# A change to a kernel

A Trainium2 kernel in raw Bass. Each change is traced through the code before it is run; then its result is given, and at the end why.

## The inputs

From the reference program:

~~~python
kernel_name = 'mk_vit_tower_d1_tok_img768_r4_102d1b'
~~~

The reference program's inputs, by name, type and shape:

~~~text
x: float32 [8, 3, 64, 64]
L0_tok_W0: float32 [64, 48]
L0_tok_b0: float32 [64]
L0_tok_W1: float32 [64, 192]
L0_tok_b1: float32 [64]
L0_tok_W2: float32 [64, 768]
L0_tok_b2: float32 [64]
L0_tok_Wf: float32 [192, 192]
L0_tok_bf: float32 [192]
L0_tok_idx0: int32 [4096]
L0_tok_idx1: int32 [1024]
L0_tok_idx2: int32 [256]
L0_attn_w_qkv: float32 [576, 192]
L0_attn_b_qkv: float32 [576]
L0_attn_w_out: float32 [192, 192]
L0_attn_b_out: float32 [192]
L0_ffn_W1: float32 [768, 192]
L0_ffn_b1: float32 [768]
L0_ffn_W2: float32 [192, 768]
L0_ffn_b2: float32 [192]
L0_ffn_s_gelu: float32 []
L0_ffn_s_out: float32 []
~~~

## The kernel

This version passes the check below. Parts that the changes do not touch are left out, as marked.

~~~python
from contextlib import ExitStack
import concourse.bass as bass
import numpy as np
from concourse import mybir
F32 = mybir.dt.float32
F32R = mybir.dt.float32r
BF16 = mybir.dt.bfloat16
U32 = mybir.dt.uint32
I32 = mybir.dt.int32
ALU = mybir.AluOpType
ACT = mybir.ActivationFunctionType
AX = mybir.AxisListType
P = 128
B, CH, IMG = 8, 3, 64
PRE = (1, 2, 4)
GP = 16
E = 64
D = 3 * E
N = IMG * IMG // GP
HALVES = N // P
TILES = B * HALVES
HEADS, DH = 12, 16
PAIRS = HEADS // 2
HID = 768
FT = HID // P
QUAD = 4
CHUNK = QUAD * P
QTOK = QUAD * N
EPS = 1e-5
RSQRT_BITS = float(0x5F3759DF)
MAGIC = 1.5 * 2.0**23
NEG_CLIP, POS_CLIP = -128.0, 127.0
# ... lines 33 to 37 left out
W_START, W_COPY, W_GATHER, W_NORM, W_LEAD = 16, 3, 8, 20, 2
PAIR_AT = {(0, g, p): (p, 32 * g) for g in range(3) for p in range(2)}
PAIR_AT.update({(1, 0, p): (p, 96) for p in range(2)})
PAIR_AT.update({(1, g, p): (2, 64 * (g - 1) + 32 * p) for g in (1, 2) for p in range(2)})
QK_ORDER = np.zeros(2 * D, np.int64)
for (_qk, _g, _p), (_m, _r) in PAIR_AT.items():
    QK_ORDER[P * _m + _r:P * _m + _r + 32] = _qk * D + 64 * _g + 32 * _p + np.arange(32)
def vit_layer(nc, a, out):
    with ExitStack() as ctx:
        top = [-(-nc.sbuf_base // 64) * 64]
        def bytes_of(shape, dt):
            return -(-int(np.prod(shape[1:])) * (2 if dt == BF16 else 4) // 64) * 64
        def sb(name, shape, dt=F32):
            t = nc.alloc_sbuf_tensor_at(name, shape, dt, offset=top[0])
            top[0] += bytes_of(shape, dt)
            return t
        def region(*sets):
            start, ends = top[0], []
            made = []
            for tensors in sets:
                top[0] = start
                made.append([sb(*t) for t in tensors])
                ends.append(top[0])
            top[0] = max(ends)
            return made
        ident = sb("ident", [P, P])
        hid = sb("hid", [P, TILES, D])
        V = sb("V", [P, TILES, 2 * D])
        XA = sb("XA", [P, 2, CHUNK], F32R)
        XB = sb("XB", [P, 2, CHUNK], F32R)
        XD = sb("XD", [P, 2, CHUNK], F32R)
# ... lines 69 to 75 left out
        w2q = sb("w2q", [P, FT, D], BF16)
        wo = sb("wo", [P, 2, D])
        bqk = sb("bqk", [P, 3])
        bv = sb("bv", [P, D])
        bo = sb("bo", [P, D])
        b1 = sb("b1", [P, FT])
        b2 = sb("b2", [P, D])
        scal = sb("scal", [P, 16])
        S_GELU, S_OUT, I_GELU, I_OUT, MAX1, SC1, SC2, C2, INV1, INV2 = 0, 1, 2, 3, 4, 6, 7, 8, 9, 10
        stats = sb("stats", [P, 2, B, 6])
        mv = sb("mv", [P, 2, B, 2])
        ve = sb("ve", [P, 2, B])
        rstd = sb("rstd", [P, 2, B])
        half_bits = sb("half_bits", [P, B], I32)
        newton = sb("newton", [P, B])
# ... lines 91 to 94 left out
        rawmax = sb("rawmax", [P, 2])
# ... lines 96 to 98 left out
        small = sb("small", [2, 4])
        ones = sb("ones", [2, P])
        busy = sb("busy", [P, CHUNK], BF16)
        aux = sb("aux", [2 * 32, N])
        NB = 6
# ... lines 104 to 125 left out
        ps = ctx.enter_context(nc.psum_tensor("ps", [P, 8, 512], F32))
        def sem(name):
            return ctx.enter_context(nc.semaphore(name))
        full = [sem(f"bank{i}_full") for i in range(8)]
        freed = [sem(f"bank{i}_freed") for i in range(8)]
        uses, count = {}, [0] * 8
        def plan(bank, *stage):
            count[bank] += 1
            uses[stage] = (bank, count[bank])
        def claim(*stage):
            bank, n = uses[stage]
            if n > 1:
                nc.tensor.wait_ge(freed[bank], n - 1)
            return ps[:, bank, :]
        def filled(ins, *stage):
            ins.then_inc(full[uses[stage][0]], 1)
        def take(eng, *stage):
            bank, n = uses[stage]
            eng.wait_ge(full[bank], n)
            return ps[:, bank, :]
        def free(ins, *stage):
            ins.then_inc(freed[uses[stage][0]], 1)
        def read(eng, *stage):
            bank, n = uses[stage]
            eng.wait_ge(freed[bank], n)
# ... lines 151 to 157 left out
        plan(2, "z2")
        for i in range(2):
            plan(3 + i, "t1", i)
        plan(0, "maxT")
        for i in range(4):
            plan((5, 6, 3, 4)[i], "z1", i)
        plan(1, "maxB")
        CH4 = [(h, q) for h in range(HALVES) for q in range(B // QUAD)]
        def plan_embedding(h):
            for q in range(2):
                plan(q, "t0", h, q)
                plan(2, "h", h, q, 0)
                plan(3, "h", h, q, 1)
        def plan_projection(h, q):
            plan(4, "xA", h, q)
            plan(5, "xD", h, q)
            for m in range(3):
                plan((6, 0, 1)[m], "qk", h, q, m)
            for i in range(2):
                plan(2 + i, "v", h, q, i)
        plan_embedding(0)
        plan_projection(0, 0)
        plan_embedding(1)
        for c in range(1, 4):
            plan_projection(*CH4[c])
# ... lines 183 to 193 left out
        loaded = {n: sem("ld_" + n) for n in (
            "idx2", "idx1", "idx0", "ident", "ffnw", "tokw", "wf", "tokb", "bf", "interp", "qkvw",
            "bqk", "bv", "bo", "b1", "b2", "scal", "wo", "aux")}
# ... lines 197 to 201 left out
        v_ones = sem("v_ones")
        dchain = sem("vector_chain")
        absmax = sem("absmax")
        blb_ready = sem("blb_ready")
        w_scaled = sem("w_scaled")
        w_split = sem("w_split")
        scales_ready = sem("scales_ready")
        w_rounded, w_clipped = sem("ffn_weights_rounded"), sem("ffn_weights_clipped")
        quantised = sem("quantised")
        xn_ready = sem("xn_ready")
# ... lines 212 to 226 left out
        NST = 24
        STEPS = [(q, g, i) for q in range(2) for g in range(3) for i in range(QUAD)]
        LEAD = 3
        PV_LAG = LEAD + 1
        N_LAG = PV_LAG + 1
        LATE = {4 * q + i: (14 + 3 * i, 12 * 2 + 1 + i)[q] for q in range(2) for i in range(QUAD)}
        late_T = {T: img for img, T in LATE.items()}
        LAST_T = max(late_T) + 2
        six, seven = {}, {}
        for T in range(LAST_T):
# ... lines 237 to 248 left out
        def _(sp):
            def load(name, dst, src):
                sp.dma_start(dst, src).then_inc(loaded[name], 16)
            load("idx2", idx2[:], a["idx2"])
            load("wf", wfT[:], a["wfT"].rearrange("(l e) o -> e l o", l=3))
            load("tokw", tw2[:], a["tw2"])
            load("tokw", tw1[:], a["tw1"])
            load("idx1", idx1[:], a["idx1"])
            load("tokw", tw0[:], a["tw0"])
            load("tokb", bl[:], a["bl"])
            load("ident", ident[:], a["ident"])
            load("bf", bf[:], a["bf"])
            load("idx0", idx0[:], a["idx0"])
            for h in range(HALVES):
# ... lines 263 to 265 left out
            load("qkvw", rawD[0:E, :], a["wqkvT"][P:D, :])
            load("qkvw", rawD[E:P, :], a["wqkvT"][P:D, :])
            load("bqk", bqk[:], a["bqk"])
            load("bv", bv[:], a["bv"].to_broadcast([P, D]))
            load("bo", bo[:], a["bo"].to_broadcast([P, D]))
            load("b1", b1[:], a["b1"])
            load("b2", b2[:], a["b2"].to_broadcast([P, D]))
# ... lines 273 to 305 left out
            def send(k, moves):
                for pairs, dst, src in moves:
                    sp.dma_start(dst, src).then_inc(slot_in[k % 3], 16)
# ... lines 309 to 345 left out
        def _(pool):
# ... lines 347 to 355 left out
            for h in range(HALVES):
                for g in range(GP):
                    nc.gpsimd.indirect_dma_start(G0t[:, h, g, :], None, a["x0"],
                                                 bass.IndirectOffsetOnAxis(idx0[:, h * GP + g:h * GP + g + 1], 0)
                                                 ).then_inc(got0[h], 16)
            pool.wait_ge(scales_ready, 1)
            for u, k in ((u1A, INV1), (u1D, INV1), (u2, INV2)):
                nc.gpsimd.tensor_scalar(u[:], u[:], scal[:, k:k + 1], MAGIC, ALU.mult, ALU.add).then_inc(w_rounded, 1)
            pool.wait_ge(loaded["bo"], 16)
            for c in range(4):
                pool.wait_ge(xn_ready, 4 * (c + 1))
                h, q = CH4[c]
                tiles = hid[:, (q * QUAD * 2 + h):(q * QUAD * 2 + h + 7):2, :]
                nc.gpsimd.tensor_tensor(tiles, tiles, bo[:].unsqueeze(1).to_broadcast([P, QUAD, D]),
                                        ALU.add).then_inc(biased, 1)
            for s in range(NST):
                pool.wait_ge(a_used, 4 * (s + 1))
# ... lines 373 to 379 left out
            def scale_y(c):
                for i in range(2):
                    read(pool, "down", c, i)
                    y = yb[:, (2 * c + i) % 4]
                    nc.gpsimd.tensor_scalar(y, y, scal[:, I_OUT:I_OUT + 1], MAGIC, ALU.mult, ALU.add).then_inc(y_scaled, 1)
            def add_residual(c):
                for i in range(2):
                    n = 2 * c + i
                    pool.wait_ge(y_rounded, n + 1)
                    t = 4 * c + 2 * i
                    nc.gpsimd.tensor_tensor(yb[:, n % 4], yb[:, n % 4], hid[:, t:t + 2, :], ALU.add).then_inc(y_ready, 1)
# ... lines 391 to 406 left out
        def _(pe):
            mm = nc.tensor.matmul
            def keep_clock(n):
                for _ in range(n):
                    mm(ps[:, 7, :], busy[:, 0:P], busy[:], start=True, stop=True)
# ... lines 412 to 457 left out
                    b = 4 * i + j
                    last = nc.tensor.transpose(o[0:K1, j * P:(j + 1) * P], G1r[:, b * K1:(b + 1) * K1], ident[:])
                filled(last, "t1", i)
            pe.wait_ge(absmax, 1)
            o = claim("maxT")
            filled(nc.tensor.transpose(o[0:2, 0:P], rawmax[:], ident[:]), "maxT")
            read(pe, "w1f")
            keep_clock(W_COPY)
            for i in range(2):
# ... lines 467 to 472 left out
                        last = mm(o[0:N1, j * D:(j + 1) * D], t1T[:, b, k * N1:(k + 1) * N1], w1f[:, k, :],
                                  start=(k == 0), stop=(k == G1 - 1))
                filled(last, "z1", i)
            read(pe, "maxT")
            o = claim("maxB")
            filled(mm(o[:, 0:2], ones[:], small[:, 2:4], start=True, stop=True), "maxB")
            def features(stage, c, src, n):
                pe.wait_ge(xn_ready, n)
                oA = claim(stage + "A", *c)
                for j in range(4):
                    last = nc.tensor.transpose(oA[:, j * P:(j + 1) * P], src[:, j, 0:P], ident[:])
                filled(last, stage + "A", *c)
                oD = claim(stage + "D", *c)
                for j in range(4):
                    last = nc.tensor.transpose(oD[0:E, j * P:(j + 1) * P], src[:, j, P:D], ident[:])
                filled(last, stage + "D", *c)
            def embedding(h):
                if h == 0:
                    keep_clock(W_GATHER)
                pe.wait_ge(by_image, 3 + h)
                for q in range(2):
                    o = claim("t0", h, q)
                    for j in range(4):
                        b = 4 * q + j
                        last = nc.tensor.transpose(o[0:F0, j * P:(j + 1) * P], G0r[:, h, b, :], ident[:])
                    filled(last, "t0", h, q)
                if h == 0:
                    pe.wait_ge(z2_moved, 16 * B)
                    pe.wait_ge(loaded["interp"], 64)
                    read(pe, "w0f")
                    for i in range(4):
                        read(pe, "z1", i)
                for q in range(2):
                    read(pe, "t0", h, q)
                    for i in range(2):
                        o = claim("h", h, q, i)
                        for j in range(2):
                            b = 4 * q + 2 * i + j
                            last = mm(o[:, j * D:(j + 1) * D], L[:, h, b, :], R[:, b, :], start=True, stop=True)
                        filled(last, "h", h, q, i)
            def projection(c):
                h, q = CH4[c]
                x = c % 2
                if c == 0:
                    pe.wait_ge(w_split, 4)
                    keep_clock(W_COPY)
                read(pe, "xA", h, q)
                read(pe, "xD", h, q)
                for m in range(3):
                    o = claim("qk", h, q, m)
                    w = slice(m * P, (m + 1) * P)
                    mm(o, whA[:, w], XA[:, x], start=True, stop=False)
                    mm(o, whA[:, w], XB[:, x], start=False, stop=False)
                    mm(o, wlA[:, w], XA[:, x], start=False, stop=False)
                    mm(o, whD[:, w], XD[:, x], start=False, stop=False)
                    filled(mm(o, wlD[:, w], XD[0:E, x], start=False, stop=True), "qk", h, q, m)
                    if m == 1 and c == 2:
                        x_features(3)
                w = slice(2 * D, 3 * D)
                for i in range(2):
                    o = claim("v", h, q, i)
                    for j in range(2):
                        t = slice((2 * i + j) * P, (2 * i + j + 1) * P)
                        oj = o[:, j * D:(j + 1) * D]
                        mm(oj, XA[:, x, t], whA[:, w], start=True, stop=False)
                        mm(oj, XB[:, x, t], whA[:, w], start=False, stop=False)
                        mm(oj, XA[:, x, t], wlA[:, w], start=False, stop=False)
                        mm(oj, XD[:, x, t], whD[:, w], start=False, stop=False)
                        last = mm(oj, XD[0:E, x, t], wlD[:, w], start=False, stop=True)
                    filled(last, "v", h, q, i)
            def x_features(c):
                features("x", CH4[c], xn[:, c % 2], 4 * (c + 1))
            embedding(0)
            keep_clock(W_NORM)
            x_features(0)
            projection(0)
            x_features(1)
# ... lines 550 to 653 left out
            def down(c):
                pe.wait_ge(hq_ready, FT * (c + 1))
                for i in range(2):
                    o = claim("down", c, i)
                    for j in range(2):
                        t = slice((2 * i + j) * P, (2 * i + j + 1) * P)
                        for f in range(FT):
                            last = mm(o[:, j * D:(j + 1) * D], qg[:, c % 2, f, t], w2q[:, f, :],
                                      start=(f == 0), stop=(f == FT - 1))
                    filled(last, "down", c, i)
# ... lines 664 to 680 left out
        def _(act):
# ... lines 682 to 708 left out
            def hi_parts(stage, c, x):
                i = take(act, stage + "A", *c)
                copy(XA[:, x], i).then_inc(hi_ready, 1)
                i = take(act, stage + "D", *c)
                copy(XD[0:E, x], i[0:E, :]).then_inc(hi_ready, 1)
            def embedding(h):
                for q in range(2):
                    i = take(act, "t0", h, q)
                    free(copy(L[N1:N1 + F0, h, 4 * q:4 * q + 4, :], i[0:F0, :].rearrange("p (b n) -> p b n", b=4)),
                         "t0", h, q)
                for q in range(2):
                    for n in range(2):
                        i = take(act, "h", h, q, n)
                        t = 2 * (4 * q + 2 * n) + h
                        free(copy(hid[:, t:t + 3:2, :], i[:, 0:2 * D].rearrange("p (b d) -> p b d", b=2)),
                             "h", h, q, n)
            def projection(c):
                h, q = CH4[c]
                act.wait_ge(w_scaled, 2)
                for m in range(3):
                    i = take(act, "qk", h, q, m)
                    dst = HL[:, m, 0, :].rearrange("p (b h n) -> p b h n", b=B, h=HALVES)[:, 4 * q:4 * q + 4, h, :]
                    nc.scalar.activation(dst, i.rearrange("p (b n) -> p b n", b=4), ACT.Identity,
                                         bias=bqk[:, m:m + 1]).then_inc(hi_ready, 1)
            def x_hi(c):
                if c >= 2:
                    take(act, "v", *CH4[c - 2], 1)
                hi_parts("x", CH4[c], c % 2)
            embedding(0)
            x_hi(0)
            projection(0)
            x_hi(1)
            embedding(1)
            for n, (u, w) in enumerate(((u1A, w1A), (u1D, w1D), (u2, w2q))):
                act.wait_ge(w_clipped, n + 1)
                nc.scalar.activation(w[:], u[:], ACT.Copy, bias=-MAGIC).then_inc(quantised, 1)
            projection(1)
            for c in range(2, 4):
                x_hi(c)
                projection(c)
            for T in range(LAST_T):
                s = T - LEAD
                for p in range(2):
                    if 0 <= s < NST:
# ... lines 753 to 774 left out
            def y_hi(c):
                if c >= 2:
                    take(act, "up", c - 2, FT - 1)
                hi_parts("y", (c,), c % 2)
            def integers(n):
                c, f = divmod(n, FT)
                act.wait_ge(clipped, n + 1)
                if c >= 2 and f == 0:
                    take(act, "down", c - 2, 1)
                nc.scalar.activation(qg[:, c % 2, f, :], rnd[:, n % NB, :], ACT.Copy, bias=-MAGIC).then_inc(hq_ready, 1)
            y_hi(0)
            act.wait_ge(loaded["b1"], 16)
            Q_LAG = 3
# ... lines 788 to 802 left out
        def _(dve):
            v = nc.vector
            chain = [0]
            def link(ins):
                ins.then_inc(dchain, 1)
                chain[0] += 1
                dve.wait_ge(dchain, chain[0])
# ... lines 810 to 823 left out
            i = take(dve, "t2", 1)
            free(v.tensor_copy(t2T[:, :, 4:8, :].rearrange("p k b n -> p b k n"),
                               i[0:K2, :].rearrange("p (b k n) -> p b k n", b=4, k=G2)), "t2", 1)
            read(dve, "bias")
            i = take(dve, "z2")
            free(v.tensor_tensor(z2[:], i[:, 0:D], ctot[:], ALU.add), "z2")
            for j in range(L1):
                dve.wait_ge(got1[j], 16)
            v.tensor_copy(G1r.rearrange("p (b j f) -> p b j f", b=B, j=L1),
                          G1t[:].rearrange("p j (b f) -> p b j f", b=B)).then_inc(by_image, 1)
            i = take(dve, "t1", 1)
            free(v.tensor_copy(t1T[:, 4:8, :], i[0:K1, :].rearrange("p (b n) -> p b n", b=4)), "t1", 1)
            dve.wait_ge(loaded["ffnw"], 64)
            v.tensor_reduce(newton[:, 0:1], u1A[:], axis=AX.X, op=ALU.max, apply_absolute_value=True)
            v.tensor_reduce(newton[:, 1:2], u1D[:], axis=AX.X, op=ALU.max, apply_absolute_value=True)
            link(v.tensor_reduce(rawmax[:, 1:2], u2[:], axis=AX.XY, op=ALU.max, apply_absolute_value=True))
            v.tensor_tensor(rawmax[:, 0:1], newton[:, 0:1], newton[:, 1:2], ALU.max).then_inc(absmax, 1)
            i = take(dve, "maxT")
            dve.wait_ge(loaded["ident"], 16)
            link(v.tensor_reduce(small[:, 0:1], i[0:2, 0:P], axis=AX.X, op=ALU.max))
            free(v.tensor_scalar(small[:, 2:4], ident[0:2, 0:2], small[:, 0:1], None, ALU.mult), "maxT")
            dve.wait_ge(loaded["qkvw"], 48)
            for raw in (rawA, rawD):
                wq = raw[:, 0:2 * P].rearrange("p (m r) -> p m r", m=2)[:, :, 0:96]
                ins = v.tensor_scalar(wq, wq, DH ** -0.5, None, ALU.mult)
            ins.then_inc(w_scaled, 1)
            dve.wait_ge(loaded["bqk"], 16)
            v.tensor_scalar(bqk[0:96, 0:2], bqk[0:96, 0:2], DH ** -0.5, None, ALU.mult).then_inc(w_scaled, 1)
            for n in (1, 3):
                i = take(dve, "z1", n)
                free(v.tensor_copy(R[0:N1, 2 * n:2 * n + 2, :], i[0:N1, 0:2 * D].rearrange("p (b d) -> p b d", b=2)),
                     "z1", n)
            i = take(dve, "maxB")
            free(v.tensor_copy(scal[:, MAX1:MAX1 + 2], i[:, 0:2]), "maxB")
            dve.wait_ge(w_split, 2)
            dve.wait_ge(w_scaled, 1)
            v.tensor_tensor(wlA[:], rawA[:], whA[:].bitcast(F32), ALU.subtract).then_inc(w_split, 1)
            v.tensor_tensor(wlD[:], rawD[0:E, :], whD[0:E, :].bitcast(F32), ALU.subtract).then_inc(w_split, 1)
            dve.wait_ge(loaded["scal"], 32)
            link(v.reciprocal(scal[:, I_GELU:I_OUT + 1], scal[:, S_GELU:S_OUT + 1]))
            read(dve, "maxB")
            link(v.tensor_scalar(scal[:, SC1:SC2 + 1], scal[:, MAX1:MAX1 + 2], 1.0 / 127.0, None, ALU.mult))
            v.tensor_tensor(scal[:, C2:C2 + 1], scal[:, S_GELU:S_GELU + 1], scal[:, SC2:SC2 + 1], ALU.mult)
            v.reciprocal(scal[:, INV1:INV2 + 1], scal[:, SC1:SC2 + 1]).then_inc(scales_ready, 1)
            def clip_weights():
                for n, u in enumerate((u1A, u1D, u2)):
                    dve.wait_ge(w_rounded, n + 1)
                    v.tensor_scalar(u[:], u[:], MAGIC - 127.0, MAGIC + 127.0, ALU.max, ALU.min).then_inc(w_clipped, 1)
            def moments(n, tiles, k0=0, k1=B):
                x = n % 2
                for k in range(k0, k1):
                    ins = v.bn_stats(stats[:, x, k, :], hid[:, tiles[k], :])
                link(ins)
                for k in range(k0, k1):
                    ins = v.bn_aggr(mv[:, x, k, :], stats[:, x, k, :])
                link(ins)
            def inverse_roots(n):
                x = n % 2
                r = rstd[:, x]
                link(v.tensor_scalar(ve[:, x], mv[:, x, :, 1], EPS, None, ALU.add))
                link(v.tensor_scalar(half_bits[:], ve[:, x].bitcast(I32), 1, None, ALU.logical_shift_right))
                link(v.tensor_scalar(r.bitcast(I32), half_bits[:], -1.0, RSQRT_BITS, ALU.mult, ALU.add))
                for _ in range(3):
                    link(v.scalar_tensor_tensor(newton[:], r, -0.5, r, ALU.mult, ALU.mult))
                    link(v.tensor_tensor(newton[:], newton[:], ve[:, x], ALU.mult))
                    link(v.scalar_tensor_tensor(r, newton[:], 1.5, r, ALU.add, ALU.mult))
            def normalise(n, k0, tiles, b):
                x = n % 2
                for j in range(4):
                    v.tensor_scalar(xn[:, b, j, :], hid[:, tiles[k0 + j], :], mv[:, x, k0 + j, 0:1],
                                    rstd[:, x, k0 + j:k0 + j + 1], ALU.subtract, ALU.mult).then_inc(xn_ready, 1)
            hi_order = [("x", 0)] + [("qk", 0, m) for m in range(3)] + [("x", 1)] + [("qk", 1, m) for m in range(3)]
            for c in range(2, 4):
# ... lines 897 to 901 left out
            def lo_parts(stage, n, c, x):
                dve.wait_ge(hi_ready, hi_at[stage, n] - 1)
                i = take(dve, stage + "A", *c)
                free(v.tensor_tensor(XB[:, x], i, XA[:, x].bitcast(F32), ALU.subtract), stage + "A", *c)
                dve.wait_ge(hi_ready, hi_at[stage, n])
                i = take(dve, stage + "D", *c)
                free(v.tensor_tensor(XD[E:P, x], i[0:E, :], XD[0:E, x].bitcast(F32), ALU.subtract), stage + "D", *c)
            def regroup(h):
                dve.wait_ge(got0[h], 16 * GP)
                v.tensor_copy(G0r[:, h].rearrange("p b (g c) -> p b g c", g=GP),
                              G0t[:, h].rearrange("p g (b c) -> p b g c", b=B)).then_inc(by_image, 1)
            half_tiles = [[2 * b + h for b in range(B)] for h in range(HALVES)]
            def half_moments(h):
                for q in range(2):
                    for n in range(2):
                        read(dve, "h", h, q, n)
                    moments(h, half_tiles[h], 4 * q, 4 * q + 4)
            def half_normalise(c):
                h, q = CH4[c]
                if c >= 2:
                    take(dve, "xD", *CH4[c - 2])
                normalise(h, 4 * q, half_tiles[h], c % 2)
            def x_lo(c):
                if c >= 2:
                    take(dve, "v", *CH4[c - 2], 1)
                lo_parts("x", c, CH4[c], c % 2)
            def qkv_out(c):
                h, q = CH4[c]
                for m in range(3):
                    dve.wait_ge(hi_ready, hi_at["qk", c, m])
                    i = take(dve, "qk", h, q, m)
                    hl = [HL[:, m, p, :].rearrange("p (b h n) -> p b h n", b=B, h=HALVES)[:, 4 * q:4 * q + 4, h, :]
                          for p in range(2)]
                    free(v.scalar_tensor_tensor(hl[1], i.rearrange("p (b n) -> p b n", b=4), bqk[:, m:m + 1],
                                                hl[0].bitcast(F32), ALU.add, ALU.subtract), "qk", h, q, m)
                for n in range(2):
                    i = take(dve, "v", h, q, n)
                    t = 2 * (4 * q + 2 * n) + h
                    free(v.tensor_tensor(V[:, t:t + 3:2, 0:2 * D:2],
                                         i[:, 0:2 * D].rearrange("p (b d) -> p b d", b=2),
                                         bv[:].unsqueeze(1).to_broadcast([P, 2, D]), ALU.add), "v", h, q, n)
            dve.wait_ge(v_ones, 1)
            dve.wait_ge(w_scaled, 2)
            dve.wait_ge(loaded["bv"], 16)
            regroup(0)
            half_moments(0)
            inverse_roots(0)
            half_normalise(0)
            half_normalise(1)
            x_lo(0)
            regroup(1)
            qkv_out(0)
            x_lo(1)
            clip_weights()
            half_moments(1)
            inverse_roots(1)
            half_normalise(2)
            qkv_out(1)
            half_normalise(3)
            for c in range(2, 4):
                x_lo(c)
                qkv_out(c)
            dve.wait_ge(biased, 4)
            quad_tiles = [list(range(8 * q, 8 * q + 8)) for q in range(2)]
            for T in range(LAST_T):
# ... lines 967 to 983 left out
                if T - 1 in late_T:
                    img = late_T[T - 1]
                    dve.wait_ge(bank7_full, seven["o", img])
                    v.tensor_tensor(hid[:, 2 * img:2 * img + 2, :], ps[:, 7, 0:2 * D].rearrange("p (t d) -> p t d", t=2),
                                    hid[:, 2 * img:2 * img + 2, :], ALU.add).then_inc(bank7_used, 1)
                if T == NST:
                    dve.wait_ge(bank7_used, seven["o", 3])
                    moments(2, quad_tiles[0], 0, 4)
                elif T == NST + 1:
                    moments(2, quad_tiles[0], 4, 8)
                elif T == NST + 2:
                    inverse_roots(2)
                elif T == NST + 3:
                    normalise(2, 0, quad_tiles[0], 0)
                elif T == NST + 4:
                    normalise(2, 4, quad_tiles[0], 1)
            lo_parts("y", 0, (0,), 0)
            dve.wait_ge(bank7_used, len(seven))
            moments(3, quad_tiles[1])
            inverse_roots(3)
            dve.wait_ge(loaded["b2"], 16)
            def add_bias(c):
                for i in range(2):
                    n = 2 * c + i
                    if n >= 4:
                        dve.wait_ge(stored[n % 4], 16 * (n // 4))
                    p = take(dve, "down", c, i)
                    free(v.scalar_tensor_tensor(yb[:, n % 4], p[:, 0:2 * D].rearrange("p (t d) -> p t d", t=2),
                                                scal[:, C2:C2 + 1], b2[:].unsqueeze(1).to_broadcast([P, 2, D]),
                                                ALU.mult, ALU.add), "down", c, i)
            def round_y(c):
                for i in range(2):
                    n = 2 * c + i
                    y = yb[:, n % 4]
                    dve.wait_ge(y_scaled, n + 1)
                    link(v.tensor_scalar(y, y, MAGIC + NEG_CLIP, MAGIC + POS_CLIP, ALU.max, ALU.min))
                    v.tensor_scalar(y, y, MAGIC, scal[:, S_OUT:S_OUT + 1], ALU.subtract, ALU.mult).then_inc(y_rounded, 1)
            for c in range(4):
                for f in range(FT):
                    n = c * FT + f
                    dve.wait_ge(rounded, n + 1)
                    v.tensor_scalar(rnd[:, n % NB, :], rnd[:, n % NB, :], MAGIC + NEG_CLIP, MAGIC + POS_CLIP,
                                    ALU.max, ALU.min).then_inc(clipped, 1)
                    if f == 0 and c >= 2:
                        round_y(c - 2)
                    if f == 3 and c < 3:
                        lo_parts("y", c + 1, (c + 1,), (c + 1) % 2)
                    if f == 4 and c < 2:
                        take(dve, "yD", c)
                        normalise(3, 4 * c, quad_tiles[1], c)
                if c:
                    add_bias(c - 1)
# ... lines 1036 to 1038 left out
def interpolation(n_in, n_out):
    w = np.zeros((n_in, n_out), np.float32)
    for j in range(n_out):
        pos = min(max((j + 0.5) * (n_in / n_out) - 0.5, 0.0), n_in - 1)
        i0 = int(np.floor(pos))
        w[i0, j] += 1.0 - (pos - i0)
        w[min(i0 + 1, n_in - 1), j] += pos - i0
    return w
def kernel(x, L0_tok_W0, L0_tok_b0, L0_tok_W1, L0_tok_b1, L0_tok_W2, L0_tok_b2, L0_tok_Wf, L0_tok_bf, L0_tok_idx0,
# ... lines 1048 to 1052 left out
    def patches(p):
        n = IMG // p
        return x.reshape(B, CH, n, p, n, p).transpose(2, 4, 0, 3, 5, 1).reshape(n * n, B * p * p * CH)
    def order(idx, n, g):
        return np.asarray(idx).view(np.uint32).reshape(n, g, GP // g).transpose(1, 0, 2).reshape(n * g, GP // g)
# ... lines 1058 to 1062 left out
    row = lambda v: np.asarray(v).reshape(1, -1)
    arrays = {
# ... lines 1065 to 1068 left out
        "wfT": np.asarray(L0_tok_Wf).T, "bl": np.stack([L0_tok_b0, L0_tok_b1, L0_tok_b2], 1), "bf": row(L0_tok_bf),
        "wqkvT": np.asarray(L0_attn_w_qkv)[np.concatenate([QK_ORDER, np.arange(2 * D, 3 * D)])].T,
        "bqk": np.asarray(L0_attn_b_qkv)[QK_ORDER].reshape(3, P).T,
        "bv": row(np.asarray(L0_attn_b_qkv)[2 * D:]), "woT": np.asarray(L0_attn_w_out).T, "bo": row(L0_attn_b_out),
        "w1T": np.asarray(L0_ffn_W1).T, "b1": np.asarray(L0_ffn_b1).reshape(FT, P).T,
        "w2T": np.asarray(L0_ffn_W2).T, "b2": row(L0_ffn_b2),
        "s_gelu": row(L0_ffn_s_gelu), "s_out": row(L0_ffn_s_out),
# ... lines 1076 to 1080 left out
    aps = {n: nc.dram_tensor(f"in_{n}", v.shape, mybir.dt.from_np(v.dtype), kind="ExternalInput").ap()
           for n, v in arrays.items()}
    out = nc.dram_tensor("out", (B, N, D), F32, kind="ExternalOutput").ap()
# ... lines 1084 to 1087 left out
~~~

## The check

Each version is built for the chip and then run in the instruction-level simulator with its race detector on. The run must end, and the outputs must be finite and agree with the reference within bounds. A version can fail by a data race, a semaphore race, a deadlock, NaN or inf, wrong values, a read of memory that it has not written, or a refusal by the build. The simulator fills memory that was never written with NaN and refuses most reads of bytes that still belong to an earlier tile.

## Change 1, to the kernel above

~~~diff
--- before.py
+++ after.py
@@ -76,7 +76,8 @@
         w2q = sb("w2q", [P, FT, D], BF16)
         wo = sb("wo", [P, 2, D])
         bqk = sb("bqk", [P, 3])
-        bv = sb("bv", [P, D])
+        bv = sb("bv", [P, 2])
+        bvb = sb("bvb", [P, 2, P])
         bo = sb("bo", [P, D])
         b1 = sb("b1", [P, FT])
         b2 = sb("b2", [P, D])
@@ -158,10 +159,9 @@
         plan(2, "z2")
         for i in range(2):
             plan(3 + i, "t1", i)
-        plan(0, "maxT")
         for i in range(4):
             plan((5, 6, 3, 4)[i], "z1", i)
-        plan(1, "maxB")
+        plan(0, "maxT")
         CH4 = [(h, q) for h in range(HALVES) for q in range(B // QUAD)]
         def plan_embedding(h):
             for q in range(2):
@@ -176,6 +176,8 @@
             for i in range(2):
                 plan(2 + i, "v", h, q, i)
         plan_embedding(0)
+        plan(1, "maxB")
+        plan(6, "bv")
         plan_projection(0, 0)
         plan_embedding(1)
         for c in range(1, 4):
@@ -203,6 +205,7 @@
         dchain = sem("vector_chain")
         absmax = sem("absmax")
         blb_ready = sem("blb_ready")
+        bvb_ready = sem("bvb_ready")
         w_scaled = sem("w_scaled")
         w_split = sem("w_split")
         scales_ready = sem("scales_ready")
@@ -252,11 +255,11 @@
             load("idx2", idx2[:], a["idx2"])
             load("wf", wfT[:], a["wfT"].rearrange("(l e) o -> e l o", l=3))
             load("tokw", tw2[:], a["tw2"])
+            load("ident", ident[:], a["ident"])
             load("tokw", tw1[:], a["tw1"])
             load("idx1", idx1[:], a["idx1"])
             load("tokw", tw0[:], a["tw0"])
             load("tokb", bl[:], a["bl"])
-            load("ident", ident[:], a["ident"])
             load("bf", bf[:], a["bf"])
             load("idx0", idx0[:], a["idx0"])
             for h in range(HALVES):
@@ -266,7 +269,7 @@
             load("qkvw", rawD[0:E, :], a["wqkvT"][P:D, :])
             load("qkvw", rawD[E:P, :], a["wqkvT"][P:D, :])
             load("bqk", bqk[:], a["bqk"])
-            load("bv", bv[:], a["bv"].to_broadcast([P, D]))
+            load("bv", bv[:], a["bv"])
             load("bo", bo[:], a["bo"].to_broadcast([P, D]))
             load("b1", b1[:], a["b1"])
             load("b2", b2[:], a["b2"].to_broadcast([P, D]))
@@ -361,7 +364,10 @@
             pool.wait_ge(scales_ready, 1)
             for u, k in ((u1A, INV1), (u1D, INV1), (u2, INV2)):
                 nc.gpsimd.tensor_scalar(u[:], u[:], scal[:, k:k + 1], MAGIC, ALU.mult, ALU.add).then_inc(w_rounded, 1)
-            pool.wait_ge(loaded["bo"], 16)
+            for n, u in enumerate((u1A, u1D, u2)):
+                pool.wait_ge(w_rounded, n + 1)
+                nc.gpsimd.tensor_scalar(u[:], u[:], MAGIC - 127.0, MAGIC + 127.0, ALU.max, ALU.min).then_inc(w_clipped, 1)
+            read(pool, "bv")
             for c in range(4):
                 pool.wait_ge(xn_ready, 4 * (c + 1))
                 h, q = CH4[c]
@@ -458,9 +464,6 @@
                     b = 4 * i + j
                     last = nc.tensor.transpose(o[0:K1, j * P:(j + 1) * P], G1r[:, b * K1:(b + 1) * K1], ident[:])
                 filled(last, "t1", i)
-            pe.wait_ge(absmax, 1)
-            o = claim("maxT")
-            filled(nc.tensor.transpose(o[0:2, 0:P], rawmax[:], ident[:]), "maxT")
             read(pe, "w1f")
             keep_clock(W_COPY)
             for i in range(2):
@@ -473,19 +476,18 @@
                         last = mm(o[0:N1, j * D:(j + 1) * D], t1T[:, b, k * N1:(k + 1) * N1], w1f[:, k, :],
                                   start=(k == 0), stop=(k == G1 - 1))
                 filled(last, "z1", i)
-            read(pe, "maxT")
-            o = claim("maxB")
-            filled(mm(o[:, 0:2], ones[:], small[:, 2:4], start=True, stop=True), "maxB")
+            pe.wait_ge(absmax, 1)
+            o = claim("maxT")
+            filled(nc.tensor.transpose(o[0:2, 0:P], rawmax[:], ident[:]), "maxT")
             def features(stage, c, src, n):
-                pe.wait_ge(xn_ready, n)
                 oA = claim(stage + "A", *c)
-                for j in range(4):
-                    last = nc.tensor.transpose(oA[:, j * P:(j + 1) * P], src[:, j, 0:P], ident[:])
-                filled(last, stage + "A", *c)
                 oD = claim(stage + "D", *c)
                 for j in range(4):
-                    last = nc.tensor.transpose(oD[0:E, j * P:(j + 1) * P], src[:, j, P:D], ident[:])
-                filled(last, stage + "D", *c)
+                    pe.wait_ge(xn_ready, n - 3 + j)
+                    lastA = nc.tensor.transpose(oA[:, j * P:(j + 1) * P], src[:, j, 0:P], ident[:])
+                    lastD = nc.tensor.transpose(oD[0:E, j * P:(j + 1) * P], src[:, j, P:D], ident[:])
+                filled(lastA, stage + "A", *c)
+                filled(lastD, stage + "D", *c)
             def embedding(h):
                 if h == 0:
                     keep_clock(W_GATHER)
@@ -543,6 +545,14 @@
             def x_features(c):
                 features("x", CH4[c], xn[:, c % 2], 4 * (c + 1))
             embedding(0)
+            read(pe, "maxT")
+            o = claim("maxB")
+            filled(mm(o[:, 0:2], ones[:], small[:, 2:4], start=True, stop=True), "maxB")
+            pe.wait_ge(loaded["wo"], 32)
+            pe.wait_ge(bvb_ready, 1)
+            o = claim("bv")
+            mm(o[:, 0:D], bvb[:, 0, :], wo[:, 0, :], start=True, stop=False)
+            filled(mm(o[:, 0:D], bvb[0:E, 1, :], wo[0:E, 1, :], start=False, stop=True), "bv")
             keep_clock(W_NORM)
             x_features(0)
             projection(0)
@@ -730,6 +740,12 @@
                     dst = HL[:, m, 0, :].rearrange("p (b h n) -> p b h n", b=B, h=HALVES)[:, 4 * q:4 * q + 4, h, :]
                     nc.scalar.activation(dst, i.rearrange("p (b n) -> p b n", b=4), ACT.Identity,
                                          bias=bqk[:, m:m + 1]).then_inc(hi_ready, 1)
+            def v_out(c):
+                h, q = CH4[c]
+                for n in range(2):
+                    i = take(act, "v", h, q, n)
+                    t = 2 * (4 * q + 2 * n) + h
+                    free(copy(V[:, t:t + 3:2, 0:2 * D:2], i[:, 0:2 * D].rearrange("p (b d) -> p b d", b=2)), "v", h, q, n)
             def x_hi(c):
                 if c >= 2:
                     take(act, "v", *CH4[c - 2], 1)
@@ -737,15 +753,18 @@
             embedding(0)
             x_hi(0)
             projection(0)
+            v_out(0)
             x_hi(1)
             embedding(1)
             for n, (u, w) in enumerate(((u1A, w1A), (u1D, w1D), (u2, w2q))):
                 act.wait_ge(w_clipped, n + 1)
                 nc.scalar.activation(w[:], u[:], ACT.Copy, bias=-MAGIC).then_inc(quantised, 1)
             projection(1)
+            v_out(1)
             for c in range(2, 4):
                 x_hi(c)
                 projection(c)
+                v_out(c)
             for T in range(LAST_T):
                 s = T - LEAD
                 for p in range(2):
@@ -824,13 +843,13 @@
             i = take(dve, "t2", 1)
             free(v.tensor_copy(t2T[:, :, 4:8, :].rearrange("p k b n -> p b k n"),
                                i[0:K2, :].rearrange("p (b k n) -> p b k n", b=4, k=G2)), "t2", 1)
-            read(dve, "bias")
-            i = take(dve, "z2")
-            free(v.tensor_tensor(z2[:], i[:, 0:D], ctot[:], ALU.add), "z2")
             for j in range(L1):
                 dve.wait_ge(got1[j], 16)
             v.tensor_copy(G1r.rearrange("p (b j f) -> p b j f", b=B, j=L1),
                           G1t[:].rearrange("p j (b f) -> p b j f", b=B)).then_inc(by_image, 1)
+            read(dve, "bias")
+            i = take(dve, "z2")
+            free(v.tensor_tensor(z2[:], i[:, 0:D], ctot[:], ALU.add), "z2")
             i = take(dve, "t1", 1)
             free(v.tensor_copy(t1T[:, 4:8, :], i[0:K1, :].rearrange("p (b n) -> p b n", b=4)), "t1", 1)
             dve.wait_ge(loaded["ffnw"], 64)
@@ -838,10 +857,6 @@
             v.tensor_reduce(newton[:, 1:2], u1D[:], axis=AX.X, op=ALU.max, apply_absolute_value=True)
             link(v.tensor_reduce(rawmax[:, 1:2], u2[:], axis=AX.XY, op=ALU.max, apply_absolute_value=True))
             v.tensor_tensor(rawmax[:, 0:1], newton[:, 0:1], newton[:, 1:2], ALU.max).then_inc(absmax, 1)
-            i = take(dve, "maxT")
-            dve.wait_ge(loaded["ident"], 16)
-            link(v.tensor_reduce(small[:, 0:1], i[0:2, 0:P], axis=AX.X, op=ALU.max))
-            free(v.tensor_scalar(small[:, 2:4], ident[0:2, 0:2], small[:, 0:1], None, ALU.mult), "maxT")
             dve.wait_ge(loaded["qkvw"], 48)
             for raw in (rawA, rawD):
                 wq = raw[:, 0:2 * P].rearrange("p (m r) -> p m r", m=2)[:, :, 0:96]
@@ -853,40 +868,41 @@
                 i = take(dve, "z1", n)
                 free(v.tensor_copy(R[0:N1, 2 * n:2 * n + 2, :], i[0:N1, 0:2 * D].rearrange("p (b d) -> p b d", b=2)),
                      "z1", n)
-            i = take(dve, "maxB")
-            free(v.tensor_copy(scal[:, MAX1:MAX1 + 2], i[:, 0:2]), "maxB")
+            i = take(dve, "maxT")
+            dve.wait_ge(loaded["ident"], 16)
+            link(v.tensor_reduce(small[:, 0:1], i[0:2, 0:P], axis=AX.X, op=ALU.max))
+            free(v.tensor_scalar(small[:, 2:4], ident[0:2, 0:2], small[:, 0:1], None, ALU.mult), "maxT")
             dve.wait_ge(w_split, 2)
             dve.wait_ge(w_scaled, 1)
             v.tensor_tensor(wlA[:], rawA[:], whA[:].bitcast(F32), ALU.subtract).then_inc(w_split, 1)
             v.tensor_tensor(wlD[:], rawD[0:E, :], whD[0:E, :].bitcast(F32), ALU.subtract).then_inc(w_split, 1)
-            dve.wait_ge(loaded["scal"], 32)
-            link(v.reciprocal(scal[:, I_GELU:I_OUT + 1], scal[:, S_GELU:S_OUT + 1]))
-            read(dve, "maxB")
-            link(v.tensor_scalar(scal[:, SC1:SC2 + 1], scal[:, MAX1:MAX1 + 2], 1.0 / 127.0, None, ALU.mult))
-            v.tensor_tensor(scal[:, C2:C2 + 1], scal[:, S_GELU:S_GELU + 1], scal[:, SC2:SC2 + 1], ALU.mult)
-            v.reciprocal(scal[:, INV1:INV2 + 1], scal[:, SC1:SC2 + 1]).then_inc(scales_ready, 1)
-            def clip_weights():
-                for n, u in enumerate((u1A, u1D, u2)):
-                    dve.wait_ge(w_rounded, n + 1)
-                    v.tensor_scalar(u[:], u[:], MAGIC - 127.0, MAGIC + 127.0, ALU.max, ALU.min).then_inc(w_clipped, 1)
-            def moments(n, tiles, k0=0, k1=B):
+            dve.wait_ge(loaded["bv"], 16)
+            v.tensor_copy(bvb[:], bv[:].unsqueeze(2).to_broadcast([P, 2, P])).then_inc(bvb_ready, 1)
+            def bn(n, tiles, k):
+                return v.bn_stats(stats[:, n % 2, k, :], hid[:, tiles[k], :])
+            def moments(n, tiles, k0, k1, started=False):
+                if not started:
+                    for k in range(k0, k1):
+                        ins = bn(n, tiles, k)
+                    link(ins)
+                for k in range(k0, k1):
+                    ins = v.bn_aggr(mv[:, n % 2, k, :], stats[:, n % 2, k, :])
+                link(ins)
+            def inverse_roots(n, k0, k1, between=()):
                 x = n % 2
-                for k in range(k0, k1):
-                    ins = v.bn_stats(stats[:, x, k, :], hid[:, tiles[k], :])
-                link(ins)
-                for k in range(k0, k1):
-                    ins = v.bn_aggr(mv[:, x, k, :], stats[:, x, k, :])
-                link(ins)
-            def inverse_roots(n):
-                x = n % 2
-                r = rstd[:, x]
-                link(v.tensor_scalar(ve[:, x], mv[:, x, :, 1], EPS, None, ALU.add))
-                link(v.tensor_scalar(half_bits[:], ve[:, x].bitcast(I32), 1, None, ALU.logical_shift_right))
-                link(v.tensor_scalar(r.bitcast(I32), half_bits[:], -1.0, RSQRT_BITS, ALU.mult, ALU.add))
-                for _ in range(3):
-                    link(v.scalar_tensor_tensor(newton[:], r, -0.5, r, ALU.mult, ALU.mult))
-                    link(v.tensor_tensor(newton[:], newton[:], ve[:, x], ALU.mult))
-                    link(v.scalar_tensor_tensor(r, newton[:], 1.5, r, ALU.add, ALU.mult))
+                r, e, w, b = rstd[:, x, k0:k1], ve[:, x, k0:k1], newton[:, k0:k1], half_bits[:, k0:k1]
+                steps = [lambda: v.tensor_scalar(e, mv[:, x, k0:k1, 1], EPS, None, ALU.add),
+                         lambda: v.tensor_scalar(b, e.bitcast(I32), 1, None, ALU.logical_shift_right),
+                         lambda: v.tensor_scalar(r.bitcast(I32), b, -1.0, RSQRT_BITS, ALU.mult, ALU.add)]
+                steps += [lambda: v.scalar_tensor_tensor(w, r, -0.5, r, ALU.mult, ALU.mult),
+                          lambda: v.tensor_tensor(w, w, e, ALU.mult),
+                          lambda: v.scalar_tensor_tensor(r, w, 1.5, r, ALU.add, ALU.mult)] * 3
+                for n_step, step in enumerate(steps):
+                    step().then_inc(dchain, 1)
+                    chain[0] += 1
+                    if n_step < len(between):
+                        between[n_step]()
+                    dve.wait_ge(dchain, chain[0])
             def normalise(n, k0, tiles, b):
                 x = n % 2
                 for j in range(4):
@@ -911,11 +927,29 @@
                 v.tensor_copy(G0r[:, h].rearrange("p b (g c) -> p b g c", g=GP),
                               G0t[:, h].rearrange("p g (b c) -> p b g c", b=B)).then_inc(by_image, 1)
             half_tiles = [[2 * b + h for b in range(B)] for h in range(HALVES)]
-            def half_moments(h):
-                for q in range(2):
-                    for n in range(2):
-                        read(dve, "h", h, q, n)
-                    moments(h, half_tiles[h], 4 * q, 4 * q + 4)
+            def scales():
+                i = take(dve, "maxB")
+                free(v.tensor_copy(scal[:, MAX1:MAX1 + 2], i[:, 0:2]), "maxB")
+                dve.wait_ge(loaded["scal"], 32)
+                link(v.reciprocal(scal[:, I_GELU:I_OUT + 1], scal[:, S_GELU:S_OUT + 1]))
+                read(dve, "maxB")
+                link(v.tensor_scalar(scal[:, SC1:SC2 + 1], scal[:, MAX1:MAX1 + 2], 1.0 / 127.0, None, ALU.mult))
+                v.tensor_tensor(scal[:, C2:C2 + 1], scal[:, S_GELU:S_GELU + 1], scal[:, SC2:SC2 + 1], ALU.mult)
+                v.reciprocal(scal[:, INV1:INV2 + 1], scal[:, SC1:SC2 + 1]).then_inc(scales_ready, 1)
+                i = take(dve, "bv")
+                dve.wait_ge(loaded["bo"], 16)
+                free(v.tensor_tensor(bo[:], i[:, 0:D], bo[:], ALU.add), "bv")
+            def half_norm(h):
+                tiles = half_tiles[h]
+                for n in range(2):
+                    read(dve, "h", h, 0, n)
+                moments(h, tiles, 0, 4)
+                for n in range(2):
+                    read(dve, "h", h, 1, n)
+                inverse_roots(h, 0, 4, [lambda k=k: bn(h, tiles, k) for k in range(4, 8)])
+                half_normalise(2 * h)
+                moments(h, tiles, 4, 8, started=True)
+                inverse_roots(h, 4, 8)
             def half_normalise(c):
                 h, q = CH4[c]
                 if c >= 2:
@@ -934,33 +968,22 @@
                           for p in range(2)]
                     free(v.scalar_tensor_tensor(hl[1], i.rearrange("p (b n) -> p b n", b=4), bqk[:, m:m + 1],
                                                 hl[0].bitcast(F32), ALU.add, ALU.subtract), "qk", h, q, m)
-                for n in range(2):
-                    i = take(dve, "v", h, q, n)
-                    t = 2 * (4 * q + 2 * n) + h
-                    free(v.tensor_tensor(V[:, t:t + 3:2, 0:2 * D:2],
-                                         i[:, 0:2 * D].rearrange("p (b d) -> p b d", b=2),
-                                         bv[:].unsqueeze(1).to_broadcast([P, 2, D]), ALU.add), "v", h, q, n)
-            dve.wait_ge(v_ones, 1)
             dve.wait_ge(w_scaled, 2)
-            dve.wait_ge(loaded["bv"], 16)
             regroup(0)
-            half_moments(0)
-            inverse_roots(0)
-            half_normalise(0)
+            half_norm(0)
+            x_lo(0)
             half_normalise(1)
-            x_lo(0)
+            scales()
             regroup(1)
             qkv_out(0)
             x_lo(1)
-            clip_weights()
-            half_moments(1)
-            inverse_roots(1)
-            half_normalise(2)
+            half_norm(1)
+            x_lo(2)
+            half_normalise(3)
             qkv_out(1)
-            half_normalise(3)
-            for c in range(2, 4):
-                x_lo(c)
-                qkv_out(c)
+            qkv_out(2)
+            x_lo(3)
+            qkv_out(3)
             dve.wait_ge(biased, 4)
             quad_tiles = [list(range(8 * q, 8 * q + 8)) for q in range(2)]
             for T in range(LAST_T):
@@ -992,15 +1015,15 @@
                 elif T == NST + 1:
                     moments(2, quad_tiles[0], 4, 8)
                 elif T == NST + 2:
-                    inverse_roots(2)
+                    inverse_roots(2, 0, 8)
                 elif T == NST + 3:
                     normalise(2, 0, quad_tiles[0], 0)
                 elif T == NST + 4:
                     normalise(2, 4, quad_tiles[0], 1)
             lo_parts("y", 0, (0,), 0)
             dve.wait_ge(bank7_used, len(seven))
-            moments(3, quad_tiles[1])
-            inverse_roots(3)
+            moments(3, quad_tiles[1], 0, 8)
+            inverse_roots(3, 0, 8)
             dve.wait_ge(loaded["b2"], 16)
             def add_bias(c):
                 for i in range(2):
@@ -1069,7 +1092,7 @@
         "wfT": np.asarray(L0_tok_Wf).T, "bl": np.stack([L0_tok_b0, L0_tok_b1, L0_tok_b2], 1), "bf": row(L0_tok_bf),
         "wqkvT": np.asarray(L0_attn_w_qkv)[np.concatenate([QK_ORDER, np.arange(2 * D, 3 * D)])].T,
         "bqk": np.asarray(L0_attn_b_qkv)[QK_ORDER].reshape(3, P).T,
-        "bv": row(np.asarray(L0_attn_b_qkv)[2 * D:]), "woT": np.asarray(L0_attn_w_out).T, "bo": row(L0_attn_b_out),
+        "bv": np.pad(np.asarray(L0_attn_b_qkv)[2 * D:], (0, E)).reshape(2, P).T, "woT": np.asarray(L0_attn_w_out).T, "bo": row(L0_attn_b_out),
         "w1T": np.asarray(L0_ffn_W1).T, "b1": np.asarray(L0_ffn_b1).reshape(FT, P).T,
         "w2T": np.asarray(L0_ffn_W2).T, "b2": row(L0_ffn_b2),
         "s_gelu": row(L0_ffn_s_gelu), "s_out": row(L0_ffn_s_out),
~~~

### Trace

1. Hunks in order.
 - SBUF: `bv` becomes [P, 2]; `bvb` [P, 2, P] is new.
 - Plans: `maxT` (bank 0) moves after `z1`; `maxB` (bank 1) and a new `bv` (bank 6) follow `plan_embedding(0)`.
 - Semaphore `bvb_ready` is new.
 - SP: `ident` loads earlier; `bv` loads without broadcast.
 - Pool: clips `u1A`, `u1D`, `u2` itself, then does `read(pool, "bv")` instead of waiting for `bo`.
 - PE: `maxT` after `z1`; `maxB` and `bv` after `embedding(0)`; `features` interleaves A and D transposes with one `xn_ready` wait per j.
 - ACT: `v_out` copies V from PSUM.
 - DVE: `G1r` copy before `z2`; `maxT` later; `bvb` broadcast; `scales`, `half_norm` and a split `inverse_roots`; V additions, `clip_weights` and the `v_ones` wait removed; chunk order changed.
 - Host: `bv` padded to 256 and shaped [128, 2].

2. Algebra of the moved bias. Host: 192 + 64 = 256, `.reshape(2, P).T`, so bv[p, k] = bias[128k + p]. `bvb[:, k, :]` repeats that along 128 columns. The two matmuls contract 128 and then `0:E` = 64 rows with `wo`, `start=True` then `start=False`, over the same 192 columns. Every partition gets bias times woT, and `free(v.tensor_tensor(bo[:], i[:, 0:D], bo[:], ALU.add), "bv")` folds it into `bo`. Normalised attention weights sum to one, so a constant added to V passes through as that constant times the output weight. The load lines of `wo` are left out; `[P, 2, D]` with a wait of 32 is consistent with rows 0–127 and 128–191 in two loads.

3. Is `bo` consumed before it is updated? Pool runs `read(pool, "bv")`, a wait on `freed[6]` for the use just assigned to `bv`. Bank 6 next goes to `qk` m=0 of chunk 0, whose claim needs that same free, so no later increment can meet the wait early. DVE waits for `loaded["bo"]` before the add. Closed by the plan order.

4. Bank turns for the moved stages. Bank 0: `maxT`, t0(0,0), qk(0,0,1). Bank 1: t0(0,1), `maxB`, qk(0,0,2). Bank 6: z1(1), `bv`, qk(0,0,0). PE issues z1, `maxT`, `embedding(0)`, `maxB`, `bv`, `x_features(0)`, `projection(0)`: the same order per bank. `small[:, 2:4]` is written before `maxT` is freed, and `read(pe, "maxT")` precedes the `maxB` matmul.

5. Does early chunk 0 lock up? DVE takes `maxT` only after z1(1) and z1(3), and PE fills `maxT` after z1; `absmax` was sent before. `bvb_ready` comes before `regroup(0)`, and PE waits for it after `embedding(0)`. DVE then runs `half_norm(0)`, sending `xn_ready` 1 to 4. PE runs `x_features(0)`, ACT `x_hi(0)`, DVE `x_lo(0)`, `half_normalise(1)`, `scales()`. `scales` takes `maxB` and `bv`, both filled before `x_features(0)`. Only then can PE claim bank 6 for qk(0,0,0); nothing DVE awaited before `scales` needs that matmul. `loaded["wo"]` is issued in left-out SP lines, so a hidden gate there is not judged.

6. `features`: chunk 0 waits for 1, 2, 3, 4; chunk 2 for 9 to 12; chunk 3 for 13 to 16. The last A transpose carries `full[A]`, the last D one `full[D]`. The PSUM rules of the Trainium skill make bank × quadrant the unit of conflict; ACT reading bank 4 while the last D transpose writes bank 5 touches another bank. Reuse of `xn` waits for `xD`, whose signal is the final transpose, after all A reads. Matmuls start and complete in program order on TensorE by the skill's TensorE page, which closes it.

7. Middle order: DVE runs `x_lo(1)`, `half_norm(1)`, `x_lo(2)`, `half_normalise(3)`, `qkv_out(1)`. Can `x_lo(2)` wait for something behind `qkv_out(1)`? It needs `x_hi(2)`, which on ACT follows `projection(1)` and `v_out(1)`. PE chunk 1 needs qk banks 6, 0, 1, free after `qkv_out(0)` and t0 of `embedding(1)`, plus v banks 2 and 3, freed by ACT. None needs `qkv_out(1)`. ACT also waits for `w_clipped` 3; Pool needs only `scales_ready` for it. `x_features(2)` needs `xn_ready` 12, sent inside `half_norm(1)`, and banks 4 and 5 from `x_lo(1)`. The PE calls after line 549 are left out; with that stage before `projection(2)` the chain moves.

8. End of that chain: `projection(2)` claims qk after `qkv_out(1)`; after m=1 it calls `x_features(3)`, needing `xn_ready` 16 from `half_normalise(3)` and banks 4 and 5 from `x_lo(2)`, both earlier on DVE. Then m=2 follows and `qkv_out(2)` can finish. `x_lo(3)` follows `x_hi(3)`, which waits for v of chunk 1. ACT issues x2, qk2, x3, qk3, and `v_out` adds nothing to `hi_ready`, so the printed part of `hi_order` stays true.

9. Split roots: steps 0 to 3 are followed by bn 4 to 7, then wait on the step's own `dchain` value. Steps 4 to 11 are waited for later, and VectorE is a strict FIFO, so the statistics precede the second `moments`. Slices 0:4 and 4:8 of `mv`, `ve`, `rstd`, `newton` and `half_bits` are disjoint. `hid` tiles for q=1 are read after `read(dve, "h", h, 1, n)`. Pool biases a chunk only after all four of its `xn_ready` increments, so it never touches unread tiles.

10. Pool clip: each one waits for `w_rounded` n+1, Pool's own increment on that buffer, which meets the skill's warning that consecutive Pool instructions are not a barrier. ACT reads after `w_clipped`. All operands are SBUF.

11. Removed `dve.wait_ge(v_ones, 1)`: does ACT's V write meet the ones fill? `v_out` writes `0:2 * D:2`, even columns only. The fill's lines are left out; if it covers only odd columns there is no overlap. For ones reaching PE, a wait on the increment of an ACT exponential covers the earlier ACT work, the fill included if ACT makes it. If the fill covers all of V, `v_out(0)` has no `v_ones` wait behind it. ACT's opening lines are also left out.

12. `G1r` before `z2`: its source waits for `got1` are kept and moved with it. The lost ordering is `take(dve, "z2")` before writing `G1r`, which matters only if `G1r` shares bytes with operands of z2; its definition is left out. `by_image` still counts G1 before `regroup(0)`. `z2` keeps its `read(dve, "bias")`.

13. V readers: the exponentials come after `v_out(3)` on ACT's FIFO. `bv` PSUM to DVE and V PSUM to ACT are legal operands. SBUF growth is 320 bytes per partition.

14. Weighing: no printed line produces a certain fault. The riskiest new access is ACT's V write without a `v_ones` wait, closed by its even-column slice if the fill takes the odd columns; next is the earlier `G1r` write. Both rest on unseen lines. The forecast is a pass, with a race as the main alternative.

Verdict before the run: it passes the check (chance of passing: 70 in 100).

### Result

The version passed the check.

## Why change 1 passed

A near version deadlocked:

~~~text
DeadlockException: Deadlock detected!
simulate(): machine quiescent with 17 timeline(s) still parked — deadlock:
  core 0 I-2286: parked on SemWait { wait: SyncWait { sync_type: semaphore, id: 108, ant_name: Some("bank0_freed"), wait_mode: sem_ge_imm, wait_value: Some(11), wait_reg: None }, receive_overhead_ns: 12 }
  core 0 I-2928: parked on SemWait { wait: SyncWait { sync_type: semaphore, id: 105, ant_name: Some("bank5_full"), wait_mode: sem_ge_imm, wait_value: Some(7), wait_reg: None }, receive_overhead_ns: 8 }
[cut]
~~~

From that version to this one:

~~~diff
--- before.py
+++ after.py
@@ -485,7 +485,8 @@
                 for j in range(4):
                     pe.wait_ge(xn_ready, n - 3 + j)
-                    nc.tensor.transpose(oD[0:E, j * P:(j + 1) * P], src[:, j, P:D], ident[:])
-                    last = nc.tensor.transpose(oA[:, j * P:(j + 1) * P], src[:, j, 0:P], ident[:])
-                filled(last, stage + "A", *c)
+                    lastA = nc.tensor.transpose(oA[:, j * P:(j + 1) * P], src[:, j, 0:P], ident[:])
+                    lastD = nc.tensor.transpose(oD[0:E, j * P:(j + 1) * P], src[:, j, P:D], ident[:])
+                filled(lastA, stage + "A", *c)
+                filled(lastD, stage + "D", *c)
             def embedding(h):
                 if h == 0:
@@ -719,5 +720,5 @@
                 i = take(act, stage + "A", *c)
                 copy(XA[:, x], i).then_inc(hi_ready, 1)
-                i = ps[:, uses[(stage + "D", *c)][0], :]
+                i = take(act, stage + "D", *c)
                 copy(XD[0:E, x], i[0:E, :]).then_inc(hi_ready, 1)
             def embedding(h):
@@ -920,5 +921,5 @@
                 free(v.tensor_tensor(XB[:, x], i, XA[:, x].bitcast(F32), ALU.subtract), stage + "A", *c)
                 dve.wait_ge(hi_ready, hi_at[stage, n])
-                i = ps[:, uses[(stage + "D", *c)][0], :]
+                i = take(dve, stage + "D", *c)
                 free(v.tensor_tensor(XD[E:P, x], i[0:E, :], XD[0:E, x].bitcast(F32), ALU.subtract), stage + "D", *c)
             def regroup(h):
@@ -953,5 +954,5 @@
                 h, q = CH4[c]
                 if c >= 2:
-                    take(dve, "xA", *CH4[c - 2])
+                    take(dve, "xD", *CH4[c - 2])
                 normalise(h, 4 * q, half_tiles[h], c % 2)
             def x_lo(c):
@@ -1052,5 +1053,5 @@
                         lo_parts("y", c + 1, (c + 1,), (c + 1) % 2)
                     if f == 4 and c < 2:
-                        take(dve, "yA", c)
+                        take(dve, "yD", c)
                         normalise(3, 4 * c, quad_tiles[1], c)
                 if c:
~~~

The easiest place to break is the reshaped `features`, where A and D transposes share one loop but fill two banks. Each planned use must raise its bank's `full` once, because `take` waits for the use number that `plan` gave. `filled(lastA, stage + "A", *c)` and `filled(lastD, stage + "D", *c)` do that. This rule comes from the code.

The near version had only `filled(last, stage + "A", *c)`, and its D readers used `i = ps[:, uses[(stage + "D", *c)][0], :]` with no wait. The D stages therefore passed, but `plan(5, "xD", h, q)` had counted four uses that never raised `bank5_full`. A later `take` with n = 7 could not be met: the message shows I-2928 parked on `bank5_full` for 7. I-2286, parked on `bank0_freed` for 11, is likely a PE wait held up downstream; the message does not name the stage.

The other changes hold too. The `bv` turn is planned before `plan_projection(0, 0)`, and `free` on it follows DVE's add into `bo`. `x_lo(2)` waits for nothing behind `qkv_out(1)` in the printed lines.

The trace in hindsight. The forecast was right. Step 6 decided it: one increment for each of the A and D banks, with the D signal last. Step 9's "VectorE is a strict FIFO" is a weak closure for `stats`: the Trainium skill says program order alone does not make a VectorE read-after-write safe, but later chain instructions and their `dchain` waits stand between the statistics and the second `moments`. Steps 5, 7, 11 and 12 rested partly on left-out lines. The result settles, in the simulator only, the doubts over the dropped `v_ones` wait and the earlier `G1r` write; a chip was not run.

To carry over. When producers for two planned banks are merged into one loop, check that each bank's `full` still gets one increment per planned use. Replacing a `take` by a bare PSUM slice can hide a missing one until a later use of that bank waits for it.
